# A change to a kernel

A Trainium2 kernel in raw Bass. Each change is traced through the code before it is run; then its result is given, and at the end why.

## The inputs

From the reference program:

~~~python
kernel_name = 'mk_perceiver_d1_seqx_r2_c2c347'
~~~

The reference program's inputs, by name, type and shape:

~~~text
x: float32 [8, 128, 512]
ctx_768: float32 [8, 2048, 384]
L0_xattn_Wq: float32 [512, 512]
L0_xattn_Wk: float32 [384, 512]
L0_xattn_Wv: float32 [384, 512]
L0_xattn_Wo: float32 [512, 512]
L0_xattn_bo: float32 [512]
L0_attn_Wq: float32 [512, 512]
L0_attn_bq: float32 [512]
L0_attn_Wk: float32 [512, 512]
L0_attn_bk: float32 [512]
L0_attn_Wv: float32 [512, 512]
L0_attn_bv: float32 [512]
L0_ffn_w1: float32 [2048, 512]
L0_ffn_b1: float32 [2048]
L0_ffn_w2: float32 [512, 2048]
L0_ffn_b2: float32 [512]
~~~

## The kernel

This version passes the check below. Parts that the changes do not touch are left out, as marked.

~~~python
import concourse.bass as bass
from concourse import mybir
from contextlib import ExitStack
F32 = mybir.dt.float32
F32R = mybir.dt.float32r
F16 = mybir.dt.float16
BF16 = mybir.dt.bfloat16
F8 = mybir.dt.float8e4
ALU = mybir.AluOpType
ACT = mybir.ActivationFunctionType
AX = mybir.AxisListType.X
RMAX = bass.bass_isa.ReduceOp.max
P = 128
B, T, D = 8, 128, 512
S, DC = 2048, 384
HEADS, DH = 8, 64
PAIRS = HEADS // 2
QUARTERS = 4
QW = S // QUARTERS
JT = QW // P
NJ = S // P
CC = DC // P
DCH = D // P
H = 4 * D
HC = H // P
VW = 2 * DH + 2
# ... lines 27 to 31 left out
def place(nc, base, spec):
    out = {}
    for name, shape, dt in spec:
        size = mybir.dt.size(dt)
        for n in shape[1:]:
            size *= n
        out[name] = nc.alloc_sbuf_tensor_at(name, shape, dt, offset=base)
        base += (size + 31) // 32 * 32
    return out, base
def perceiver_kernel(nc, x, ctx_t, xwq, xwk, xwv, xwo, xbo, awq, abq, awk, abk, awv, abv,
                     w1_t, b1, w2_t, b2, out):
    base0 = (nc.sbuf_base + 63) // 64 * 64
    keep, base = place(nc, base0, [
# ... lines 45 to 52 left out
    early, late_base = place(nc, base, [
# ... lines 54 to 58 left out
    va, l1_base = place(nc, late_base, [("v", [P, NJ, HEADS, VW], F16)])
    first, end0 = place(nc, l1_base, [
        ("x_in", [P, B, D], F32), ("xt_h", [P, DCH, B * T], F32R), ("xt_l", [P, DCH, B * T], F32R),
        ("wq_raw", [P, DCH, D], F32), ("wq_h", [P, DCH, D], F32R), ("wq_l", [P, DCH, D], F32R),
    ])
    cross, end1 = place(nc, l1_base, [
        ("st0", [P, NJ, 2 * T], F32), ("st1", [P, NJ, 2 * T], F32),
        ("p_h", [P, NJ, 2 * T], F16), ("p_l", [P, NJ, 2 * T], F16),
        ("k_h", [P, 2, QW], F32R), ("k_l", [P, 2, QW], F32R),
        ("qd_h", [P, PAIRS, 2 * T], F32R), ("qd_l", [P, PAIRS, 2 * T], F32R),
# ... lines 69 to 97 stand in the diff
    (x_in, xt_h, xt_l, wq_raw, wq_h, wq_l) = first.values()
# ... lines 99 to 110 stand in the diff
        def psum(name, shape):
            return ctx.enter_context(nc.psum_tensor(name, shape, F32))
        def sem(name):
            return ctx.enter_context(nc.semaphore(name))
        kv_ps = [psum(f"kv_ps{i}", [P, 512]) for i in range(2)]
        s_ps = [psum(f"s_ps{i}", [P, 1024]) for i in range(2)]
        o_ps = [psum(f"o_ps{i}", [P, 512]) for i in range(2)]
        t_bank = [s_ps[i // 2][:, 512 * (i % 2):512 * (i % 2) + 512] for i in range(4)]
        const_ready = sem("const_ready")
        small_landed = sem("small_landed")
        x_landed = [sem(f"x_landed{r}") for r in range(B)]
        wq_landed = [sem(f"wq_landed{c}") for c in range(DCH)]
# ... lines 123 to 134 left out
        raw_landed = [sem(f"raw_landed{c}") for c in range(CC)]
        raw_scaled = sem("raw_scaled")
        raw_hi = sem("raw_hi")
        raw_split = sem("raw_split")
# ... lines 139 to 146 left out
        s_staged = sem("s_staged")
# ... lines 148 to 154 left out
        p_ready = sem("p_ready")
        pv_done = sem("pv_done")
        o_copied = sem("o_copied")
# ... lines 158 to 166 stand in the diff
        xb_ready = sem("xb_ready")
        acc_filled = sem("acc_filled")
        acc_copied = sem("acc_copied")
        x1_ready = sem("x1_ready")
        ln_step = sem("ln_step")
        xn2_ready = sem("xn2_ready")
        x1n_ready = sem("x1n_ready")
        mm2_filled = sem("mm2_filled")
        mm2_copied_a = sem("mm2_copied_a")
        mm2_copied_v = sem("mm2_copied_v")
        logit_filled = sem("logit_filled")
        logit_masked = sem("logit_masked")
# ... lines 179 to 182 left out
        read_filled = sem("read_filled")
        x2_ready = sem("x2_ready")
        raw3_landed = [sem(f"raw3_landed{i}") for i in range(4)]
        raw4_landed = [sem(f"raw4_landed{i}") for i in range(2)]
        w1_hi = sem("w1_hi")
        w1_split = sem("w1_split")
        w2_q8 = sem("w2_q8")
        w2_ready = sem("w2_ready")
        b2_f16 = sem("b2_f16")
        b2_ready = sem("b2_ready")
        h_filled = sem("h_filled")
        h_q8 = sem("h_q8")
        h_ready = sem("h_ready")
# ... lines 196 to 200 left out
        def nq(b, p, q):
            return 16 * b + 4 * p + q
# ... lines 203 to 206 left out
        def k_at(b, p, q):
            return QUARTERS + q if opening(b, p) else 2 * nq(b, p, q) + 1
        def v_bank(b, p, q):
            return kv_ps[q % 2 if opening(b, p) else 0]
        def k_bank(b, p, q):
            return kv_ps[q % 2 if opening(b, p) else 1]
# ... lines 213 to 218 stand in the diff
            j = 8 * (p % 2) + 2 * q
            return slice(j, j + 2), slice(4 * (p // 2), 4 * (p // 2) + 4)
        @block.sync
        def _(sp):
            def load_raw(c, src, g_at):
                if not (isinstance(g_at, int) and g_at == 0):
                    sp.wait_ge(raw_split, 3 * g_at + c - 2)
                sp.dma_start(raw[:, c, :], src).then_inc(raw_landed[c], 16)
            for c in range(DCH):
                sp.dma_start(wq_raw[:, c, :], xwq[c * P:(c + 1) * P, :]).then_inc(wq_landed[c], 16)
            for c in range(CC):
                load_raw(c, xwv[c * P:(c + 1) * P, :], WV_GROUP)
            for q in range(QUARTERS):
                if ctx_group(0, q) == WK_GROUP + 1:
                    for c in range(CC):
                        load_raw(c, xwk[c * P:(c + 1) * P, :], WK_GROUP)
                for c in range(CC):
                    load_raw(c, ctx_t[0, q, c], ctx_group(0, q))
            with sp.Fori(1, B) as b:
# ... lines 238 to 261 stand in the diff
            sp.wait_ge(out_stored, 16 * B)
        @block.tensor
        def _(pe):
            def three_passes(acc, lefts, rights, n):
                (lh, ll), (rh, rl) = lefts, rights
                todo = [(lh, rh, c) for c in range(n)] + [(ll, rh, c) for c in range(n)] + [(lh, rl, c) for c in range(n)]
                for i, (a, m, c) in enumerate(todo):
                    mm = pe.matmul(acc, a(c), m(c), start=(i == 0), stop=(i == len(todo) - 1))
                return mm
            def k_quarter(b, p, q):
                if opening(b, p):
                    pe.wait_ge(raw_split, 3 * max(ctx_group(b, q), WK_GROUP) + 3)
                elif p == 0 and q:
                    pe.wait_ge(raw_split, 3 * ctx_group(b, q) + 3)
                pe.wait_ge(kv_split, k_at(b, p, q) - 1)
                cols = slice(p * P, p * P + P)
                three_passes(k_bank(b, p, q)[:, :],
                             (lambda c: wk_h[:, c, cols], lambda c: wk_l[:, c, cols]),
                             (lambda c: ctx_h[:, q, c, :], lambda c: ctx_l[:, q, c, :]), CC).then_inc(kv_filled, 1)
            def v_tiles(b, p, q):
                if p == 0 and q % 2 == 0 and (opening(b, p) or q == 0):
                    pe.wait_ge(raw_split, 3 * ctx_group(b, q // 2) + 3)
# ... lines 284 to 287 left out
                for j in (tiles.start, tiles.start + 1):
                    rows = slice(j % JT * P, j % JT * P + P)
                    half = (j - tiles.start) * 256
                    mm = three_passes(v_bank(b, p, q)[:, half:half + 256],
# ... lines 292 to 368 left out
                stage(b + 1, 1)
            stage(B - 1, 2)
            stage(B - 1, 3)
# ... lines 372 to 407 stand in the diff
                    else:
                        pe.wait_ge(mm2_copied_v, copied_v)
                acc = t_bank[i % 4]
                if what < 2:
                    cols, rows = slice(t * P, t * P + P), slice(half * 512, half * 512 + 512)
                    mm = three_passes(acc, (lambda c: w_h[1 + what][:, c, cols], lambda c: w_l[1 + what][:, c, cols]),
                                      (lambda c: at_h[:, c, rows], lambda c: at_l[:, c, rows]), DCH)
                else:
                    rows = slice((4 * half + t) * P, (4 * half + t) * P + P)
                    mm = three_passes(acc, (lambda c: at_h[:, c, rows], lambda c: at_l[:, c, rows]),
                                      (lambda c: w_h[3][:, c, :], lambda c: w_l[3][:, c, :]), DCH)
                mm.then_inc(mm2_filled, 1)
            def logits(b):
                pe.wait_ge(mm2_copied_a, 8 * (b // 4) + 8)
# ... lines 422 to 428 stand in the diff
                mm.then_inc(logit_filled, 1)
            def read(b):
                pe.wait_ge(probn_ready, b + 1)
# ... lines 432 to 472 stand in the diff
                mm.then_inc(y_filled, 1)
        @block.scalar
        def _(act):
            for r in range(B):
                act.dma_start(x_in[:, r, :], x[r]).then_inc(x_landed[r], 16)
            for row, src in ((bo_row, xbo), (bv_row, abv), (b2_row, b2)):
                act.dma_start(row[:, :], src.rearrange("(a n) -> a n", a=1).broadcast_to([P, D]))\
                    .then_inc(small_landed, 16)
            for col, src in ((bq_col, abq), (bk_col, abk), (b1_col, b1)):
                act.dma_start(col[:, :], src).then_inc(small_landed, 16)
# ... lines 483 to 490 left out
            def stage_scores(b, p, q):
                act.wait_ge(s_filled, nq(b, p, q) + 1)
                act.activation(st[p % 2][:, JT * q:JT * q + JT, :],
                               s_ps[q % 2][:, :].rearrange("p (j i) -> p j i", j=JT), ACT.Copy).then_inc(s_staged, 1)
            def exps(b, p, q):
                act.wait_ge(sub_done, nq(b, p, q) + 1)
                t = st[p % 2][:, JT * q:JT * q + JT, :]
                act.activation(t, t, ACT.Exp, scale=SCALE, bias=SHIFT).then_inc(exp_done, 1)
            def weights_high(b, p, q):
                act.wait_ge(exp_done, nq(b, p, q) + 1)
                if not (isinstance(b, int) and b == 0 and p == 0):
                    act.wait_ge(pv_done, nq(b, p, q) - 3)
                act.activation(p_h[:, JT * q:JT * q + JT, :], st[p % 2][:, JT * q:JT * q + JT, :], ACT.Copy)\
                    .then_inc(ph_act, 1)
# ... lines 505 to 511 left out
            def o_copy(b, p):
                act.wait_ge(pv_done, nq(b, p, 3) + 1)
                act.activation(o_raw[:, p % 2, :, :], o_ps[p % 2][:, 0:2 * VW].rearrange("p (h d) -> p h d", h=2),
                               ACT.Copy).then_inc(o_copied, 1)
# ... lines 516 to 569 left out
            with act.Fori(0, B - 1) as b:
                stage(b, 2)
                stage(b, 3)
                stage(b + 1, 0)
# ... lines 574 to 598 stand in the diff
                dst, col = ((q2, bq_col), (k2, bk_col))[what]
                act.activation(dst[:, t, half * 512:half * 512 + 512], t_bank[i % 4], ACT.Identity,
                               bias=col[:, t:t + 1]).then_inc(mm2_copied_a, 1)
            def prob_exp(b):
                act.wait_ge(nmax_ready, b + 1)
                if b >= 2:
# ... lines 605 to 627 stand in the diff
                dve.wait_ge(raw_landed[c], 16 * g_at + 16)
                src = raw[:, c, :]
                if scale is not None:
                    dve.tensor_scalar(src, src, scale, None, ALU.mult).then_inc(raw_scaled, 1)
                    dve.wait_ge(raw_scaled, c + 1)
                dve.tensor_copy(dst, src).then_inc(raw_hi, 1)
            def raw_low(hi, lo, c, i):
                dve.wait_ge(raw_hi, i + 1)
                dve.tensor_tensor(lo, raw[:, c, :], f32(hi), ALU.subtract).then_inc(raw_split, 1)
# ... lines 637 to 645 left out
            def v_low(b, p, q):
                dve.wait_ge(kv_hi, v_at(b, p, q) + 1)
                tiles, heads = v_rows_of(p, q)
                dve.tensor_tensor(v[:, tiles, heads, DH + 1:2 * DH + 1],
                                  v_bank(b, p, q)[:, :].rearrange("p (j h d) -> p j h d", j=2, d=DH),
                                  v[:, tiles, heads, 0:DH], ALU.subtract).then_inc(kv_split, 1)
# ... lines 652 to 656 left out
            def maximum(b, p):
                half_maximum(b, p, 1)
                dve.wait_ge(half_done, 2 * (4 * b + p) + 2)
                dve.tensor_tensor(part_max[:, p % 2, :], half_max[:, 0, :], half_max[:, 1, :], ALU.max)\
                    .then_inc(part_done, 1)
            def subtract(b, p, q):
                if q == 0:
                    dve.wait_ge(max_done, 4 * b + p + 1)
                t = st[p % 2][:, JT * q:JT * q + JT, :]
                m = row_max[:, p % 2, :].rearrange("p (a i) -> p a i", a=1).broadcast_to([P, JT, 2 * T])
                dve.tensor_tensor(t, t, m, ALU.subtract).then_inc(sub_done, 1)
            def weights_high(b, p, q):
                dve.wait_ge(exp_done, nq(b, p, q) + 1)
                if not (isinstance(b, int) and b == 0 and p == 0):
                    dve.wait_ge(pv_done, nq(b, p, q) - 3)
                dve.tensor_copy(p_h[:, JT * q:JT * q + JT, :], st[p % 2][:, JT * q:JT * q + JT, :]).then_inc(ph_dve, 1)
# ... lines 673 to 705 left out
            def turned_low_x(r):
                dve.wait_ge(xt_hi, r + 1)
                rows = slice(r * P, r * P + P)
                dve.tensor_tensor(xt_l[:, :, rows], t_bank[r % 4].rearrange("p (c n) -> p c n", c=DCH),
                                  f32(xt_h[:, :, rows]), ALU.subtract).then_inc(xt_ready, 1)
# ... lines 711 to 726 left out
            for c in range(CC):
                raw_high(wk_h[:, c, :], c, WK_GROUP)
                dve.wait_ge(raw_split, 3 * ctx_group(0, 0) + 3)
                raw_low(wk_h[:, c, :], wk_l[:, c, :], c, 3 * WK_GROUP + c)
            for q in range(1, QUARTERS):
                ctx_high(0, q)
            for q in range(QUARTERS):
                v_low(0, 0, q)
# ... lines 735 to 743 stand in the diff
                last_batch = isinstance(b, int) and b == B - 1
                for q in range(QUARTERS):
                    if q == 1 and (begun or p >= 1):
                        maximum(*prev)
                    if q == 2 and (begun or p >= 1):
                        subtract(*prev, 0)
# ... lines 750 to 776 left out
            with dve.Fori(0, B - 1) as b:
                stage(b, 2)
                stage(b, 3)
                stage(b + 1, 0)
# ... lines 781 to 822 stand in the diff
                dve.tensor_tensor(v2[:, 4 * half + t, :], t_bank[i % 4], bv_row[:, :], ALU.add).then_inc(mm2_copied_v, 1)
            def mask_logits(b):
                dve.wait_ge(logit_filled, b + 1)
                if b >= 2:
                    dve.wait_ge(prob_ready, b - 1)
                dve.tensor_tensor(logit[:, b % 2, :], kv_ps[0][:, 0:T], causal[:, :], ALU.add).then_inc(logit_masked, 1)
                dve.wait_ge(logit_masked, b + 1)
                dve.tensor_reduce(nmax[:, b:b + 1], logit[:, b % 2, :], AX, ALU.max, negate=True).then_inc(nmax_ready, 1)
            def prob_norm(b):
                dve.wait_ge(prob_ready, b + 1)
                dve.reciprocal(prec[:, b:b + 1], psum_row[:, b:b + 1]).then_inc(prec_ready, 1)
                dve.wait_ge(prec_ready, b + 1)
                if b >= 2:
                    dve.wait_ge(read_filled, b - 1)
                dve.tensor_scalar(probn[:, b % 2, :], prob[:, b % 2, :], prec[:, b:b + 1], D ** -0.5,
                                  ALU.mult, ALU.mult).then_inc(probn_ready, 1)
            def add_read(b):
# ... lines 840 to 888 stand in the diff
                    dve.wait_ge(y_ready, r - 1)
                dve.tensor_tensor(y16[:, r % 2, :], o_ps[r % 2][:, :], b2_row[:, :], ALU.add).then_inc(y_q16, 1)
        @block.gpsimd
        def _(pool):
            pool.memset(ident[:, :], 0.0).then_inc(const_ready, 1)
# ... lines 894 to 896 left out
            pool.affine_select(out=ident[:, :], in_=ident[:, :], compare_op=ALU.not_equal, fill=1.0,
                               base=0, pattern=[[-1, P]], channel_multiplier=1).then_inc(const_ready, 1)
            pool.affine_select(out=causal[:, :], in_=causal[:, :], compare_op=ALU.is_ge, fill=MASKED,
                               base=0, pattern=[[1, P]], channel_multiplier=-1).then_inc(const_ready, 1)
            pool.memset(v[:, :, :, DH:DH + 1], 1.0).then_inc(v_ones, 1)
            pool.memset(v[:, :, :, VW - 1:VW], 0.0).then_inc(v_ones, 1)
            def inverse_root(var, root, power, i):
                pool.tensor_scalar(root, var, EPS, None, ALU.add).then_inc(eps_added, 1)
                pool.wait_ge(eps_added, i + 1)
                pool.tensor_tensor(root, root, power, ALU.pow).then_inc(rstd_ready, 1)
            def raw_low(hi, lo, c, i):
                pool.wait_ge(raw_hi, i + 1)
                pool.tensor_tensor(lo, raw[:, c, :], f32(hi), ALU.subtract).then_inc(raw_split, 1)
# ... lines 910 to 912 left out
            def all_max(b, p):
                pool.wait_ge(part_done, 4 * b + p + 1)
                pool.tensor_tensor(token[:, :], exponent[:, 0:1], exponent[:, 0:1], ALU.add)
                pool.partition_all_reduce(row_max[:, p % 2, :], part_max[:, p % 2, :], P, RMAX).then_inc(max_done, 1)
            def weights_low(b, p, q):
                if q < 2:
                    pool.wait_ge(ph_act, 2 * (4 * b + p) + q + 1)
                else:
                    pool.wait_ge(ph_dve, 2 * (4 * b + p) + q - 1)
                t = slice(JT * q, JT * q + JT)
                pool.tensor_tensor(p_l[:, t, :], st[p % 2][:, t, :], p_h[:, t, :], ALU.subtract).then_inc(p_ready, 1)
# ... lines 924 to 926 left out
            def x_inverse_deviation(half):
                rows = slice(4 * half, 4 * half + 4)
# ... lines 929 to 956 left out
            with pool.Fori(0, B - 1) as b:
                stage(b, 2)
                stage(b, 3)
                stage(b + 1, 0)
# ... lines 961 to 996 stand in the diff
def kernel(**inputs):
    import numpy as np
    import concourse.bacc as bacc
    from concourse.bass_utils import run_bass_kernel_spmd
    a = {k: np.asarray(t) for k, t in inputs.items()}
    columns = lambda t: np.ascontiguousarray(t.reshape(-1, P).T)
# ... lines 1003 to 1022 left out
~~~

## The check

Each version is built for the chip and then run in the instruction-level simulator with its race detector on. The run must end, and the outputs must be finite and agree with the reference within bounds. A version can fail by a data race, a semaphore race, a deadlock, NaN or inf, wrong values, a read of memory that it has not written, or a refusal by the build. The simulator fills memory that was never written with NaN and refuses most reads of bytes that still belong to an earlier tile. The race detector takes semaphore waits and drains, with what follows from them, as order. Queue order serves between TensorE's matmuls and transposes, except in the row-tile case below; on another engine it does not order a compute instruction's write after an earlier compute instruction's read, whatever the distance. It also counts as data races, when nothing orders them, two engines on one PSUM bank and 32-partition quadrant, reads included; two matmuls from different row tiles of one tiling mode into one bank and quadrant; and two Pool instructions in which different Q7 cores both read or both write the same 16 partitions, the cores being counted from each operand's start partition. A wait on an engine's compute instruction covers its earlier compute instructions. Most reads of SBUF or PSUM bytes last written under another tensor's name are refused, padding included.

## Change 1, to the kernel above

~~~diff
--- before.py
+++ after.py
@@ -69,29 +69,38 @@
         ("half_max", [P, 2, 2 * T], F32), ("part_max", [P, 2, 2 * T], F32), ("row_max", [P, 2, 2 * T], F32),
         ("o_raw", [P, 2, 2, VW], F32),
     ])
-    selfw, end2 = place(nc, base, [
+    proj, proj_end = place(nc, base, [
         ("wo_h", [P, DCH, D], F32R), ("wo_l", [P, DCH, D], F32R),
+        ("ot_h", [P, DCH, B * T], F32R), ("ot_l", [P, DCH, B * T], F32R),
+    ])
+    raw_base = base + 2 * QUARTERS * CC * QW * 4
+    assert proj_end <= raw_base
+    resid, resid_end = place(nc, raw_base + CC * QW * 4, [
+        ("xr", [P, B, D], F32), ("raw3", [P, 4, DCH, P], F32),
+    ])
+    assert resid_end <= late_base
+    turned, turned_end = place(nc, late_base, [("at_h", [P, DCH, B * T], F32R), ("at_l", [P, DCH, B * T], F32R)])
+    assert turned_end <= l1_base
+    selfa, end3 = place(nc, l1_base, [
         ("aq_h", [P, DCH, D], F32R), ("aq_l", [P, DCH, D], F32R),
         ("ak_h", [P, DCH, D], F32R), ("ak_l", [P, DCH, D], F32R),
         ("av_h", [P, DCH, D], F32R), ("av_l", [P, DCH, D], F32R),
-        ("raw2", [P, 3, D], F32),
-    ])
-    assert end2 <= late_base
-    last, end3 = place(nc, late_base, [
-        ("xr", [P, B, D], F32), ("at_h", [P, DCH, B * T], F32R), ("at_l", [P, DCH, B * T], F32R),
-        ("q2", [P, DCH, B * T], F32), ("k2", [P, DCH, B * T], F32), ("v2", [P, B, D], F32),
+        ("v2", [P, B, D], F32),
         ("logit", [P, 2, T], F32), ("prob", [P, 2, T], F32), ("probn", [P, 2, T], F32),
         ("nmax", [P, B], F32), ("psum_row", [P, B], F32), ("prec", [P, B], F32),
     ])
-    ffn, end4 = place(nc, base, [
-        ("w1_h", [P, 4, DCH, P], F32R), ("w1_l", [P, 4, DCH, P], F32R), ("raw3", [P, 4, DCH, P], F32),
+    wo_size = 4 * DCH * D
+    qk, qk_end = place(nc, base + 2 * wo_size, [("q2", [P, DCH, B * T], F32), ("k2", [P, DCH, B * T], F32)])
+    assert qk_end <= raw_base
+    ffn1, ffn1_end = place(nc, base, [("w1_h", [P, 4, DCH, P], F32R), ("w1_l", [P, 4, DCH, P], F32R)])
+    assert ffn1_end <= base + 2 * wo_size
+    hidden, _ = place(nc, base + 2 * wo_size, [("hq", [P, HC, B * T], BF16)])
+    ffn2, _ = place(nc, l1_base, [
         ("w2_b", [P, HC, D], BF16), ("raw4", [P, 2, D], F32), ("w2_8", [P, 2, D], F8),
         ("h_8", [P, 2, D], F8), ("y16", [P, 2, D], F16),
     ])
-    assert end4 <= late_base
-    hq = nc.alloc_sbuf_tensor_at("hq", [P, HC, B * T], BF16, offset=late_base + 3 * 16384)
     assert max(end0, end1, end3) <= nc.sbuf_usable_end, (end0, end1, end3)
-    g = {**keep, **early, **va, **first, **cross, **selfw, **last, **ffn}
+    g = {**keep, **early, **va, **first, **cross, **proj, **resid, **turned, **selfa, **qk, **ffn1, **hidden, **ffn2}
     (q_then_o, ident, causal, bo_row, bv_row, b2_row, bq_col, bk_col, b1_col, b2_half, stats, mean_var, rstd, exponent, token) = keep.values()
     (ctx_h, ctx_l, raw, wk_h, wk_l, wv_h, wv_l) = early.values()
     v = g["v"]
@@ -99,12 +108,12 @@
     st = [g["st0"], g["st1"]]
     p_h, p_l, k_h, k_l, qd_h, qd_l = (g[n] for n in ("p_h", "p_l", "k_h", "k_l", "qd_h", "qd_l"))
     half_max, part_max, row_max, o_raw = (g[n] for n in ("half_max", "part_max", "row_max", "o_raw"))
-    raw2 = g["raw2"]
     w_h = [g["wo_h"], g["aq_h"], g["ak_h"], g["av_h"]]
     w_l = [g["wo_l"], g["aq_l"], g["ak_l"], g["av_l"]]
     w_dram = [xwo, awq, awk, awv]
-    (xr, at_h, at_l, q2, k2, v2, logit, prob, probn, nmax, psum_row, prec) = last.values()
-    (w1_h, w1_l, raw3, w2_b, raw4, w2_8, h_8, y16) = ffn.values()
+    xr, raw3, ot_h, ot_l, at_h, at_l, q2, k2, v2 = (g[n] for n in ("xr", "raw3", "ot_h", "ot_l", "at_h", "at_l", "q2", "k2", "v2"))
+    logit, prob, probn, nmax, psum_row, prec = (g[n] for n in ("logit", "prob", "probn", "nmax", "psum_row", "prec"))
+    w1_h, w1_l, hq, w2_b, raw4, w2_8, h_8, y16 = (g[n] for n in ("w1_h", "w1_l", "hq", "w2_b", "raw4", "w2_8", "h_8", "y16"))
     def f32(ap):
         return ap.bitcast(F32)
     with ExitStack() as ctx:
@@ -158,9 +167,6 @@
         o_step = sem("o_step")
         o_ready = sem("o_ready")
         xr_landed = [sem(f"xr_landed{r}") for r in range(B)]
-        raw2_landed = [sem(f"raw2_landed{i}") for i in range(3)]
-        raw2_hi = sem("raw2_hi")
-        raw2_split = sem("raw2_split")
         tr_filled = sem("tr_filled")
         tr_hi = sem("tr_hi")
         tr_split = sem("tr_split")
@@ -213,6 +219,19 @@
         WV_GROUP, WK_GROUP = 0, 2
         def ctx_group(b, q):
             return (1, 3, 4, 5)[q] if isinstance(b, int) and b == 0 else 4 * b + 2 + q
+        def weight_slot(i):
+            return i % CC, ctx_group(B - 1, QUARTERS) + i // CC
+        def weight_split_count(i):
+            c, g_at = weight_slot(i)
+            return CC * g_at + c + 1
+        turns = [(0, r) for r in range(B - 1)] + [(1, 0), (1, 1), (0, B - 1)] + [(1, r) for r in range(2, B)] + \
+            [(2, r) for r in range(B)]
+        def turn_at(what, r):
+            return turns.index((what, r))
+        def turn_bank(what, r):
+            return kv_ps[1 if what == 2 and r < 4 else turn_at(what, r) % 2]
+        def hidden_tile(m):
+            return 4 * (m // 8) + m % 4, m % 8 // 4
         def before(b, p, back=1):
             return (b, p - back) if p >= back else (b - 1, p - back + PAIRS)
         def v_rows_of(p, q):
@@ -238,24 +257,33 @@
                 for q in range(QUARTERS):
                     for c in range(CC):
                         load_raw(c, ctx_t[b, q, c], ctx_group(b, q))
+            def load_weight(i):
+                c, g_at = weight_slot(i)
+                load_raw(c, w_dram[i // 4][(i % 4) * P:(i % 4 + 1) * P, :], g_at)
+            for i in range(3):
+                load_weight(i)
             sp.wait_ge(kv_filled, k_at(B - 1, 3, 3) + 1)
-            for i in range(16):
-                if i >= 3:
-                    sp.wait_ge(raw2_split, i - 2)
-                sp.dma_start(raw2[:, i % 3, :], w_dram[i // 4][(i % 4) * P:(i % 4 + 1) * P, :])\
-                    .then_inc(raw2_landed[i % 3], 16)
-                if i == 3:
-                    sp.wait_ge(o_ready, B * PAIRS)
-                    for r in range(B):
-                        sp.dma_start(xr[:, r, :], x[r]).then_inc(xr_landed[r], 16)
-            sp.wait_ge(mm2_filled, 24)
-            for i in range(HC):
+            for r in range(4):
+                sp.dma_start(xr[:, r, :], x[r]).then_inc(xr_landed[r], 16)
+            load_weight(3)
+            for r in range(4, B):
+                sp.dma_start(xr[:, r, :], x[r]).then_inc(xr_landed[r], 16)
+            for i in range(4, 16):
+                load_weight(i)
+            def load_w1(i):
                 if i >= 4:
                     sp.wait_ge(w1_split, i - 3)
                 sp.dma_start(raw3[:, i % 4, :, :], w1_t[i]).then_inc(raw3_landed[i % 4], 16)
+            def load_w2(i):
                 if i >= 2:
                     sp.wait_ge(w2_q8, i - 1)
                 sp.dma_start(raw4[:, i % 2, :], w2_t[i * P:(i + 1) * P, :]).then_inc(raw4_landed[i % 2], 16)
+            for i in range(8):
+                load_w1(i)
+            sp.wait_ge(mm2_filled, 24)
+            due = [(8 * (i // 4) - 11.5 + i % 4, load_w1, i) for i in range(8, HC)] + [(2 * i - 3, load_w2, i) for i in range(HC)]
+            for _, load, i in sorted(due, key=lambda d: d[0]):
+                load(i)
             for r in range(B):
                 sp.wait_ge(y_ready, r + 1)
                 sp.dma_start(out[r], xr[:, r, :]).then_inc(out_stored, 16)
@@ -372,36 +400,43 @@
             s_quarter(B - 1, 3, 3)
             for q in (1, 2, 3):
                 pv_quarter(B - 1, 2, q)
-            for q in range(QUARTERS):
-                pv_quarter(B - 1, 3, q)
-            def transposes(i, src):
-                if i >= 2:
-                    pe.wait_ge(tr_split, i - 1)
+            def turn(what, r):
+                at = turn_at(what, r)
+                if what == 0:
+                    pe.wait_ge(o_ready, PAIRS * r + PAIRS)
+                elif what == 1:
+                    pe.wait_ge(xn2_ready, r + 1)
+                else:
+                    pe.wait_ge(xn2_ready, B + r + 1)
+                if what == 2 and r < 4:
+                    pe.wait_ge(tr_split, at)
+                elif what == 2 and r == 4:
+                    pe.wait_ge(logit_masked, B)
+                elif at >= 2:
+                    pe.wait_ge(tr_split, at - 1)
                 for c in range(DCH):
-                    mm = pe.transpose(kv_ps[i % 2][:, c * P:c * P + P], src[:, i % B, c * P:c * P + P], ident[:, :])
+                    mm = pe.transpose(turn_bank(what, r)[:, c * P:c * P + P], q_then_o[:, r, c * P:c * P + P], ident[:, :])
                 mm.then_inc(tr_filled, 1)
-            pe.wait_ge(o_ready, B * PAIRS)
-            for r in range(B):
-                transposes(r, q_then_o)
-            pe.wait_ge(raw2_split, 4)
-            for r in range(B):
-                pe.wait_ge(tr_split, r + 1)
-                if r >= 2:
-                    pe.wait_ge(x1_ready, r - 1)
+            def project_out(r):
+                pe.wait_ge(tr_split, turn_at(0, r) + 1)
+                if r < 2:
+                    pe.wait_ge(s_staged, nq(B - 1, 3, 2) + 1)
+                elif r < 4:
+                    pe.wait_ge(s_staged, nq(B - 1, 3, 3) + 1)
+                else:
+                    pe.wait_ge(x1_ready, r - 3)
+                if r == 0:
+                    pe.wait_ge(raw_split, weight_split_count(3))
                 rows = slice(r * P, r * P + P)
-                three_passes(o_ps[r % 2][:, :], (lambda c: at_h[:, c, rows], lambda c: at_l[:, c, rows]),
+                three_passes(t_bank[r % 4], (lambda c: ot_h[:, c, rows], lambda c: ot_l[:, c, rows]),
                              (lambda c: w_h[0][:, c, :], lambda c: w_l[0][:, c, :]), DCH).then_inc(acc_filled, 1)
-                if r >= 2:
-                    pe.wait_ge(xn2_ready, r - 1)
-                    transposes(B + r - 2, q_then_o)
-            for r in (6, 7):
-                pe.wait_ge(xn2_ready, r + 1)
-                transposes(B + r, q_then_o)
             def project(i):
                 half, what, t = i // 12, i % 12 // 4, i % 4
-                pe.wait_ge(raw2_split, 4 * what + 8)
-                pe.wait_ge(tr_split, B + 4 * half + 4)
-                if i >= 4:
+                pe.wait_ge(raw_split, weight_split_count(4 * what + 7))
+                pe.wait_ge(tr_split, turn_at(1, 4 * half + 3) + 1)
+                if i < 4:
+                    pe.wait_ge(x1_ready, 5 + i)
+                else:
                     copied_a, copied_v = 8 * ((i - 4) // 12) + min((i - 4) % 12 + 1, 8), 4 * ((i - 4) // 12) + (i - 4) % 12 - 7
                     if (i - 4) % 12 < 8:
                         pe.wait_ge(mm2_copied_a, copied_a)
@@ -422,7 +457,7 @@
                 if b >= 1:
                     pe.wait_ge(logit_masked, b)
                 else:
-                    pe.wait_ge(tr_split, 2 * B)
+                    pe.wait_ge(tr_split, turn_at(1, B - 1) + 1)
                 rows = slice(b * P, b * P + P)
                 for c in range(DCH):
                     mm = pe.matmul(kv_ps[0][:, 0:T], k2[:, c, rows], q2[:, c, rows], start=(c == 0), stop=(c == DCH - 1))
@@ -432,41 +467,75 @@
                 pe.wait_ge(mm2_copied_v, b + 1)
                 if b >= 2:
                     pe.wait_ge(x2_ready, b - 1)
+                pe.matmul(o_ps[b % 2][:, :], probn[:, b % 2, :], v2[:, b, :], start=True, stop=True).then_inc(read_filled, 1)
+            def hidden_product(m):
+                i, half = hidden_tile(m)
+                pe.wait_ge(w1_split, i + 1)
+                pe.wait_ge(tr_split, turn_at(2, 4 * half + 3) + 1)
+                if m >= 4:
+                    pe.wait_ge(h_q8, m - 3)
                 else:
-                    pe.wait_ge(x1_ready, B)
-                pe.matmul(o_ps[b % 2][:, :], probn[:, b % 2, :], v2[:, b, :], start=True, stop=True).then_inc(read_filled, 1)
-            for i in range(12):
+                    pe.wait_ge(mm2_copied_v, 5 + m)
+                rows = slice(half * 512, half * 512 + 512)
+                three_passes(t_bank[m % 4], (lambda c: w1_h[:, i % 4, c, :], lambda c: w1_l[:, i % 4, c, :]),
+                             (lambda c: at_h[:, c, rows], lambda c: at_l[:, c, rows]), DCH).then_inc(h_filled, 1)
+            for r in range(B - 1):
+                turn(0, r)
+            project_out(0)
+            project_out(1)
+            for q in range(QUARTERS):
+                pv_quarter(B - 1, 3, q)
+                if q < 3:
+                    project_out(q + 2)
+            turn(1, 0)
+            turn(1, 1)
+            project_out(5)
+            turn(0, B - 1)
+            turn(1, 2)
+            project_out(6)
+            turn(1, 3)
+            project_out(7)
+            for i in range(4):
+                turn(1, 4 + i)
                 project(i)
-            for i in range(12, 24):
+            for i in range(4, 13):
                 project(i)
-                if i % 3 == 2:
-                    logits(i // 3 - 4)
-                    if i >= 15:
-                        read(i // 3 - 5)
-            for b in range(4, B):
-                logits(b)
-                read(b - 1)
-            read(B - 1)
-            pe.wait_ge(logit_masked, B)
-            for r in range(B):
-                pe.wait_ge(xn2_ready, B + r + 1)
-                transposes(2 * B + r, q_then_o)
-            for i in range(HC):
-                pe.wait_ge(w1_split, i + 1)
-                for half in range(2):
-                    m = 2 * i + half
-                    if i == 0:
-                        pe.wait_ge(tr_split, 2 * B + 4 * half + 4)
-                    if m >= 4:
-                        pe.wait_ge(h_q8, m - 3)
-                    rows = slice(half * 512, half * 512 + 512)
-                    three_passes(t_bank[m % 4], (lambda c: w1_h[:, i % 4, c, :], lambda c: w1_l[:, i % 4, c, :]),
-                                 (lambda c: at_h[:, c, rows], lambda c: at_l[:, c, rows]), DCH).then_inc(h_filled, 1)
-            pe.wait_ge(h_ready, 2 * HC)
+            logits(0)
+            for i in range(13, 16):
+                project(i)
+                logits(i - 12)
+                read(i - 13)
+            project(16)
+            read(3)
+            for i in range(17, 20):
+                project(i)
+                turn(2, i - 17)
+            project(20)
+            logits(4)
+            turn(2, 3)
+            for i in range(21, 24):
+                project(i)
+                logits(i - 16)
+                read(i - 17)
+            hidden_product(0)
+            read(7)
+            hidden_product(1)
+            turn(2, 4)
+            turn(2, 5)
+            hidden_product(2)
+            turn(2, 6)
+            hidden_product(3)
+            turn(2, 7)
+            for m in range(4, 2 * HC):
+                hidden_product(m)
             pe.wait_ge(w2_ready, HC)
             for r in range(B):
+                if r % 4 == 0:
+                    pe.wait_ge(h_ready, 2 * HC - 4 + r)
                 if r >= 2:
                     pe.wait_ge(y_q16, r - 1)
+                else:
+                    pe.wait_ge(x2_ready, B)
                 for i in range(HC):
                     mm = pe.matmul(o_ps[r % 2][:, :], hq[:, i, r * P:r * P + P], w2_b[:, i, :],
                                    start=(i == 0), stop=(i == HC - 1))
@@ -574,25 +643,11 @@
                 stage(b + 1, 1)
             stage(B - 1, 2)
             stage(B - 1, 3)
-            stage_scores(B - 1, 3, 3)
-            o_copy(B - 1, 2)
-            for q in range(QUARTERS):
-                exps(B - 1, 3, q)
-                if q < 2:
-                    weights_high(B - 1, 3, q)
-            o_copy(B - 1, 3)
-            def turned_high(i):
-                act.wait_ge(tr_filled, i + 1)
-                if B <= i < 2 * B:
-                    act.wait_ge(acc_filled, i - B + 1)
-                if 2 * B <= i:
-                    act.wait_ge(mm2_filled, 24)
-                r = i % B
-                act.activation(at_h[:, :, r * P:r * P + P], kv_ps[i % 2][:, :].rearrange("p (c n) -> p c n", c=DCH),
+            def turned_high(what, r):
+                act.wait_ge(tr_filled, turn_at(what, r) + 1)
+                dst = ot_h if what == 0 else at_h
+                act.activation(dst[:, :, r * P:r * P + P], turn_bank(what, r)[:, :].rearrange("p (c n) -> p c n", c=DCH),
                                ACT.Copy).then_inc(tr_hi, 1)
-            for i in range(2 * B):
-                turned_high(i)
-            act.wait_ge(small_landed, 96)
             def q_or_k(i):
                 half, what, t = i // 12, i % 12 // 4, i % 4
                 act.wait_ge(mm2_filled, i + 1)
@@ -605,23 +660,52 @@
                     act.wait_ge(probn_ready, b - 1)
                 act.activation(prob[:, b % 2, :], logit[:, b % 2, :], ACT.Exp, bias=nmax[:, b:b + 1],
                                accum_out=psum_row[:, b:b + 1]).then_inc(prob_ready, 1)
-            for i in range(8):
-                q_or_k(i)
-            for i in range(12, 20):
-                q_or_k(i)
-                if i in (15, 18):
-                    prob_exp((i - 15) // 3)
-            for b in range(2, B):
-                prob_exp(b)
-            for i in range(2 * B, 3 * B):
-                turned_high(i)
-            for m in range(2 * HC):
-                i, half = m // 2, m % 2
+            def hidden_round(m):
+                i, half = hidden_tile(m)
                 act.wait_ge(h_filled, m + 1)
                 if m >= 2:
                     act.wait_ge(h_ready, m - 1)
                 act.activation(h_8[:, m % 2, :], t_bank[m % 4], ACT.Relu, bias=b1_col[:, i:i + 1],
                                saturate=False).then_inc(h_q8, 1)
+            stage_scores(B - 1, 3, 3)
+            o_copy(B - 1, 2)
+            for r in range(3):
+                turned_high(0, r)
+            exps(B - 1, 3, 0)
+            turned_high(0, 3)
+            exps(B - 1, 3, 1)
+            weights_high(B - 1, 3, 0)
+            turned_high(0, 4)
+            exps(B - 1, 3, 2)
+            weights_high(B - 1, 3, 1)
+            turned_high(0, 5)
+            exps(B - 1, 3, 3)
+            turned_high(0, 6)
+            o_copy(B - 1, 3)
+            for turned_at in range(B - 1, B + 5):
+                turned_high(*turns[turned_at])
+            act.wait_ge(small_landed, 96)
+            for i in range(4):
+                q_or_k(i)
+                if i < 3:
+                    turned_high(1, 5 + i)
+            for i in range(4, 8):
+                q_or_k(i)
+            for i in range(12, 16):
+                q_or_k(i)
+                prob_exp(i - 12)
+            q_or_k(16)
+            for i in range(17, 20):
+                q_or_k(i)
+                turned_high(2, i - 17)
+            prob_exp(4)
+            turned_high(2, 3)
+            for b in range(5, B):
+                prob_exp(b)
+            for m in range(2 * HC):
+                hidden_round(m)
+                for r in {1: (4, 5), 2: (6,), 3: (7,)}.get(m, ()):
+                    turned_high(2, r)
         @block.vector
         def _(dve):
             def raw_high(dst, c, g_at, scale=None):
@@ -735,9 +819,14 @@
             dve.wait_ge(qd_zero, 2)
             for p in range(PAIRS):
                 q_low(0, p)
-            def w_high(i):
-                dve.wait_ge(raw2_landed[i % 3], 16 * (i // 3) + 16)
-                dve.tensor_copy(w_h[i // 4][:, i % 4, :], raw2[:, i % 3, :]).then_inc(raw2_hi, 1)
+            def split_weight(i):
+                if i in (4, 8):
+                    dve.wait_ge(p_ready, nq(B - 1, 1 + i // 4, 3) + 1)
+                if i == 12:
+                    dve.wait_ge(pv_done, nq(B - 1, 3, 3) + 1)
+                (c, g_at), hi, lo = weight_slot(i), w_h[i // 4][:, i % 4, :], w_l[i // 4][:, i % 4, :]
+                raw_high(hi, c, g_at)
+                raw_low(hi, lo, c, CC * g_at + c)
             def stage(b, p):
                 prev, prev2 = before(b, p), before(b, p, 2)
                 begun = not (isinstance(b, int) and b == 0)
@@ -781,42 +870,29 @@
                 stage(b + 1, 1)
             stage(B - 1, 2)
             stage(B - 1, 3)
-            maximum(B - 1, 3)
-            for q in range(QUARTERS):
-                subtract(B - 1, 3, q)
-            o_norm(B - 1, 2)
-            weights_high(B - 1, 3, 2)
-            weights_high(B - 1, 3, 3)
-            for i in range(4):
-                w_high(i)
-            o_norm(B - 1, 3)
-            def turned_low(i):
-                dve.wait_ge(tr_hi, i + 1)
-                rows = slice(i % B * P, i % B * P + P)
-                dve.tensor_tensor(at_l[:, :, rows], kv_ps[i % 2][:, :].rearrange("p (c n) -> p c n", c=DCH),
-                                  f32(at_h[:, :, rows]), ALU.subtract).then_inc(tr_split, 1)
-            def norm(i, ready, n):
+            def turned_low(what, r):
+                at = turn_at(what, r)
+                dve.wait_ge(tr_hi, at + 1)
+                rows = slice(r * P, r * P + P)
+                hi, lo = (ot_h, ot_l) if what == 0 else (at_h, at_l)
+                dve.tensor_tensor(lo[:, :, rows], turn_bank(what, r)[:, :].rearrange("p (c n) -> p c n", c=DCH),
+                                  f32(hi[:, :, rows]), ALU.subtract).then_inc(tr_split, 1)
+            def row_moments(i):
                 r = i % B
-                dve.wait_ge(ready, n)
                 dve.bn_stats(stats[:, r, :], xr[:, r, :]).then_inc(ln_step, 1)
                 dve.wait_ge(ln_step, i + 1)
                 dve.bn_aggr(mean_var[:, r, :], stats[:, r, :]).then_inc(var_ready, 1)
+            def norm(i):
+                r = i % B
                 dve.wait_ge(rstd_ready, i + 3)
                 dve.tensor_scalar(q_then_o[:, r, :], xr[:, r, :], mean_var[:, r, 0:1], rstd[:, r:r + 1],
                                   ALU.subtract, ALU.mult).then_inc(xn2_ready, 1)
-            for i in range(B):
-                turned_low(i)
-            for r in range(B):
+            def residual(r):
                 dve.wait_ge(acc_filled, r + 1)
                 dve.wait_ge(xb_ready, r + 1)
-                dve.tensor_tensor(xr[:, r, :], o_ps[r % 2][:, :], xr[:, r, :], ALU.add).then_inc(x1_ready, 1)
-                norm(r, x1_ready, r + 1)
-                if r >= 1:
-                    turned_low(B + r - 1)
-                if r % 2:
-                    for i in range(4 + 3 * (r // 2), 7 + 3 * (r // 2)):
-                        w_high(i)
-            turned_low(2 * B - 1)
+                dve.tensor_tensor(xr[:, r, :], t_bank[r % 4], xr[:, r, :], ALU.add).then_inc(x1_ready, 1)
+                dve.wait_ge(x1_ready, r + 1)
+                row_moments(r)
             def v_rows(i):
                 half, t = i // 12, i % 4
                 dve.wait_ge(mm2_filled, i + 1)
@@ -840,49 +916,103 @@
                 dve.wait_ge(read_filled, b + 1)
                 dve.wait_ge(x1n_ready, b + 1)
                 dve.tensor_tensor(xr[:, b, :], o_ps[b % 2][:, :], xr[:, b, :], ALU.add).then_inc(x2_ready, 1)
+                dve.wait_ge(x2_ready, b + 1)
+                row_moments(B + b)
+            def w1_high(i):
+                dve.wait_ge(raw3_landed[i % 4], 16 * (i // 4) + 16)
+                if i >= 4:
+                    dve.wait_ge(h_filled, 8 * (i // 4 - 1) + 5 + i % 4)
+                else:
+                    dve.wait_ge(acc_filled, B)
+                dve.tensor_copy(w1_h[:, i % 4, :, :], raw3[:, i % 4, :, :]).then_inc(w1_hi, 1)
+            def w2_round(i):
+                dve.wait_ge(raw4_landed[i % 2], 16 * (i // 2) + 16)
+                dve.tensor_copy(w2_8[:, i % 2, :], raw4[:, i % 2, :], saturate=False).then_inc(w2_q8, 1)
+                dve.wait_ge(w2_q8, i + 1)
+                dve.tensor_copy(w2_b[:, i, :], w2_8[:, i % 2, :]).then_inc(w2_ready, 1)
+            maximum(B - 1, 3)
+            for i in range(3):
+                split_weight(i)
+            turned_low(0, 0)
+            subtract(B - 1, 3, 0)
+            turned_low(0, 1)
+            subtract(B - 1, 3, 1)
+            turned_low(0, 2)
+            subtract(B - 1, 3, 2)
+            turned_low(0, 3)
+            subtract(B - 1, 3, 3)
+            split_weight(3)
+            turned_low(0, 4)
+            weights_high(B - 1, 3, 2)
+            turned_low(0, 5)
+            weights_high(B - 1, 3, 3)
+            turned_low(0, 6)
+            o_norm(B - 1, 2)
+            residual(0)
+            for r in range(1, 5):
+                residual(r)
+                norm(r - 1)
+            o_norm(B - 1, 3)
+            turned_low(1, 0)
+            turned_low(1, 1)
+            for i in range(4, 6):
+                split_weight(i)
+            residual(5)
+            norm(4)
+            turned_low(0, 7)
+            turned_low(1, 2)
+            for i in range(6, 8):
+                split_weight(i)
+            residual(6)
+            norm(5)
+            turned_low(1, 3)
+            residual(7)
+            norm(6)
+            turned_low(1, 4)
+            norm(7)
+            for i in range(8, 16):
+                if i < 11:
+                    turned_low(1, i - 3)
+                split_weight(i)
             dve.wait_ge(small_landed, 96)
             dve.tensor_copy(b2_half[:, :], b2_row[:, :]).then_inc(b2_f16, 1)
             dve.wait_ge(b2_f16, 1)
             dve.tensor_copy(b2_row[:, :], b2_half[:, :]).then_inc(b2_ready, 1)
             for i in range(8, 12):
                 v_rows(i)
+                w1_high(i - 8)
             for b in range(4):
                 mask_logits(b)
                 prob_norm(b)
                 if b >= 1:
                     add_read(b - 1)
-            for i in range(20, 24):
-                v_rows(i)
-            for b in range(4, B):
+                    norm(B + b - 1)
+            add_read(3)
+            norm(B + 3)
+            for r in range(3):
+                turned_low(2, r)
+            v_rows(20)
+            mask_logits(4)
+            prob_norm(4)
+            turned_low(2, 3)
+            for b in range(5, B):
+                v_rows(16 + b)
                 mask_logits(b)
                 prob_norm(b)
                 add_read(b - 1)
-                norm(B + b - 4, x2_ready, b - 3)
-            add_read(B - 1)
-            for b in range(4, B):
-                norm(B + b, x2_ready, b + 1)
-            for i in range(2 * B, 3 * B):
-                turned_low(i)
-            def w1_high(i):
-                dve.wait_ge(raw3_landed[i % 4], 16 * (i // 4) + 16)
-                if i >= 4:
-                    dve.wait_ge(h_filled, 2 * (i - 4) + 2)
-                dve.tensor_copy(w1_h[:, i % 4, :, :], raw3[:, i % 4, :, :]).then_inc(w1_hi, 1)
-            def w2_round(i):
-                dve.wait_ge(raw4_landed[i % 2], 16 * (i // 2) + 16)
-                dve.tensor_copy(w2_8[:, i % 2, :], raw4[:, i % 2, :], saturate=False).then_inc(w2_q8, 1)
-                dve.wait_ge(w2_q8, i + 1)
-                dve.tensor_copy(w2_b[:, i, :], w2_8[:, i % 2, :]).then_inc(w2_ready, 1)
-            for i in range(4):
-                w1_high(i)
-                w2_round(i)
+                norm(B + b - 1)
+            add_read(7)
+            norm(B + 7)
             for m in range(2 * HC):
-                i, half = m // 2, m % 2
+                i, half = hidden_tile(m)
                 dve.wait_ge(h_q8, m + 1)
                 dve.tensor_copy(hq[:, i, half * 512:half * 512 + 512], h_8[:, m % 2, :]).then_inc(h_ready, 1)
+                for r in {1: (4, 5), 2: (6,), 3: (7,)}.get(m, ()):
+                    turned_low(2, r)
                 if half and i + 4 < HC:
                     w1_high(i + 4)
-                    w2_round(i + 4)
+                if m % 2:
+                    w2_round(m // 2)
             for r in range(B):
                 dve.wait_ge(y_filled, r + 1)
                 if r >= 2:
@@ -961,36 +1091,37 @@
                 stage(b + 1, 1)
             stage(B - 1, 2)
             stage(B - 1, 3)
-            all_max(B - 1, 3)
-            for q in range(QUARTERS):
-                weights_low(B - 1, 3, q)
-            def w_low(i):
-                pool.wait_ge(raw2_hi, i + 1)
-                pool.tensor_tensor(w_l[i // 4][:, i % 4, :], raw2[:, i % 3, :], f32(w_h[i // 4][:, i % 4, :]),
-                                   ALU.subtract).then_inc(raw2_split, 1)
-            for i in range(4):
-                w_low(i)
-            pool.wait_ge(small_landed, 96)
-            for r in range(B):
+            def add_bias(r):
                 pool.wait_ge(xr_landed[r], 16)
                 pool.tensor_tensor(xr[:, r, :], xr[:, r, :], bo_row[:, :], ALU.add).then_inc(xb_ready, 1)
             def inverse_deviation(i):
                 r = i % B
                 pool.wait_ge(var_ready, i + 1)
                 inverse_root(mean_var[:, r, 1:2], rstd[:, r:r + 1], exponent[:, 0:1], i + 2)
-            for r in range(B):
-                inverse_deviation(r)
+            def add_norm(r):
                 pool.wait_ge(xn2_ready, r + 1)
                 pool.tensor_tensor(xr[:, r, :], xr[:, r, :], q_then_o[:, r, :], ALU.add).then_inc(x1n_ready, 1)
-                if r % 2:
-                    for i in range(4 + 3 * (r // 2), 7 + 3 * (r // 2)):
-                        w_low(i)
-            for i in range(B, 2 * B):
-                inverse_deviation(i)
-            for i in range(HC):
+            def w1_low(i):
                 pool.wait_ge(w1_hi, i + 1)
                 pool.tensor_tensor(w1_l[:, i % 4, :, :], raw3[:, i % 4, :, :], f32(w1_h[:, i % 4, :, :]),
                                    ALU.subtract).then_inc(w1_split, 1)
+            all_max(B - 1, 3)
+            pool.wait_ge(small_landed, 96)
+            add_bias(0)
+            for q in range(QUARTERS):
+                weights_low(B - 1, 3, q)
+            inverse_deviation(0)
+            for r in range(1, B):
+                add_bias(r)
+                inverse_deviation(r)
+            for r in range(B):
+                add_norm(r)
+            for i in range(4):
+                w1_low(i)
+            for i in range(B, 2 * B):
+                inverse_deviation(i)
+            for i in range(4, HC):
+                w1_low(i)
             for r in range(B):
                 pool.wait_ge(y_q16, r + 1)
                 pool.tensor_tensor(xr[:, r, :], xr[:, r, :], y16[:, r % 2, :], ALU.add).then_inc(y_ready, 1)
~~~

### Trace

1. Hunks in order.
 - SBUF plan: `proj`, `resid`, `turned`, `selfa`, `qk`, `ffn1`, `hidden`, `ffn2` replace `selfw`, `last`, `ffn`; `raw2` goes.
 - Semaphores: `raw2_*` removed. Helpers added: `weight_slot`, `turns`, `turn_bank`, `hidden_tile`.
 - SP: weights go through `raw`; `xr`, w1 and w2 loads are reordered.
 - PE: `turn`, `project_out` (now `t_bank`), `project`, `hidden_product`, new interleave.
 - ACT, DVE, Pool: matching tails. DVE now makes the low half of the weights.

2. Space, from `base`. `ctx_h` and `ctx_l` are 24576 bytes each, so `raw_base` is +49152; `raw` takes 6144 and four wk/wv tensors of 6144 bring `late_base` to +79872. `proj` is 8192+8192+16384+16384 = 49152, exactly `raw_base`. `resid` is 16384+8192 = 24576 from +55296, exactly `late_base`. `turned` is 32768 against v's 33280. `selfa` is 49152+16384+3072+96 = 68704, below `cross` at 73760 and `first` at 73728. Every assertion holds.

3. Are the wk/wv bytes and `ctx` free when overwritten? `xr` and `raw3` loads follow `sp.wait_ge(kv_filled, k_at(B - 1, 3, 3) + 1)`: nq = 127, so 256, the last K product, which covers earlier PE reads. `wo_h` lies on `ctx_h`; DVE writes it after `maximum(B - 1, 3)`. The wait inside `half_maximum` is left out, but its data are the staged last scores, which PE computes after all K and V products. `ot_h`/`ot_l` are written after `tr_filled`, later still on PE.

4. The `raw` ring: weight 0 is c=0, g=34. `load_raw` waits for `raw_split` 100, the split of group 33 c=0. Weight 3 waits 103 = `weight_split_count(0)`. Weight 15 is c=0, g=39 and waits 115, weight 12's count. Could Pool and DVE increments of `raw_split` mix? Pool's last is at most the 102nd, and PE needed all 102 before the last batch's last products, which DVE follows through the scores. DVE alone makes 103 onward.

5. The `cross` bytes. `aq` covers `st0`, `ak` covers `st1`, `av` covers `p_h`/`p_l`. `split_weight` waits at i=4 for p_ready of pair 2 (st0's last reader), at i=8 for pair 3, at i=12 for the last `pv_done`. `v2` covers k/qd and is written after `mm2_filled` 9, behind the score matmuls on PE. `logit`, `prob`, `probn` and `nmax` cover `half_max` and `part_max`, whose readers precede `max_done`, which DVE waits for in `subtract`.

6. `at_h` covers `v`. The first `turn(1, 0)` follows `pv_quarter(B - 1, 3, 3)` on PE, and ACT waits on its `tr_filled`, so v is dead. `q2`/`k2` cover `ot_h`/`ot_l`: `project(0)` comes after `project_out(7)`, and `q_or_k(0)` waits `mm2_filled` 1. `hq` covers q2/k2: the first cast follows `hidden_product(0)`, issued after `logits(7)`. `w1_h` covers `wo_h`: `acc_filled` B closes it. w2 buffers cover aq and `ak_h`; their loads follow `mm2_filled` 24, and `h_8` follows `h_filled` 1.

7. Turn order: index 7 is (1,0), 8 (1,1), 9 (0,7), 10 to 15 (1,2) to (1,7), 16 to 23 (2,r). PE issues exactly this. ACT does 0 to 6, then `turns[7..12]`, then (1,5) to (1,7), then (2,r). DVE does (0,0) to (0,6), (1,0), (1,1), (0,7), (1,2) and so on. All three agree.

8. PSUM `kv_ps`: at ≥ 2 waits `tr_split` at−1, the previous user of that bank. (2,0) to (2,3) all use bank 1 and wait `tr_split` ≥ at, so each sees its predecessor read; bank 0 then serves logits, with `logits(0)` behind `tr_split` 16. (2,4) at 20 uses bank 0 behind `logit_masked` 8; (2,5) at 21 uses bank 1 behind 20, covering (2,3); (2,6) waits 21, (2,7) waits 22. The first two turns have no `tr_split` wait, but the last score needs `k_l`, subtracted out of the other bank after V's; the exact wait in `s_quarter` is in left-out lines.

9. `t_bank`: projections 0 and 1 wait staging of quarter 2, 2 and 3 of quarter 3, r ≥ 4 wait `x1_ready` r−3. `project(0..3)` wait `x1_ready` 5 to 8; `project(12)` waits v count 1, `project(16)` a count 9. `hidden_product(0..3)` wait v counts 5 to 8, the readers of projects 20 to 23. `read(0)` lost its `x1_ready` wait: `o_ps` was last read by `o_copy`, and `turn(0, 7)` waits `o_ready` 32 from `o_norm(7,3)`, which consumes that copy. The output product waits `x2_ready` B.

10. Deadlock over the first tail. `turn(0,2)` needs `turned_low(0,0)`, which DVE does before subtract 0. ACT's `turned_high(0,3)` after exp 0 needs turn (0,3) and `turned_low(0,1)`, before subtract 1. `turned_low(0,5)` needs ACT past weights 1, already fed. `project_out(4)` needs residual 0, then pv 3 lets `o_copy(7,3)` go. DVE's residual 4 needs `acc_filled` 5, issued before pv 3. Pool does bias 0, the low weights, deviation 0, bias 1, matching residual r / norm r−1. `turn(0,7)` needs `turned_low(1,0)`, after `o_norm(7,3)`. No cycle.

11. Middle: `turned_low(1,5)` at i=8 needs ACT past `q_or_k(0)`, and `project(0)` needs weights up to 7, split earlier. `norm(8)` needs Pool past `w1_low(3)`, with `w1_high(3)` before it. `turned_low(2,0)` needs `q_or_k(17)`, PE needs only a count 10. `logits(4)` needs a count 16, which ACT reaches before `turned_high(2,2)`. `add_read(7)` needs `read(7)` after `hidden_product(0)`, whose `tr_split` 20 is `turned_low(2,3)`, done earlier.

12. Hidden layer: m=0..3 are i=0..3 half 0, m=4..7 the same i half 1, m=8 is i=4, m=31 is i=15. `w1_high(4)` runs at m=4 and waits `h_filled` 5, the last use of its slot; `w1_high(15)` at m=23 waits 24. m ≥ 4 waits `tr_split` 24 from turns done by m=3. The sorted SP loads: w1(8) due 4.5 needs the split at m=4; w2(j) due 2j−3 needs w2 round j−2 at m=2j−3. Each is due before it is consumed, so SP never blocks on a later step. Output r=0 waits `h_ready` 28 (half 0 ends at m=27), r=4 waits 32.

13. Same-engine write after read on DVE. `w2_8` slot reuse two rounds later: DVE's h_ready at m=2j−2 gates ACT round 2j, whose `h_q8` DVE awaits before round j. `stats` and `mean_var` row 0 for `row_moments(8)`: `x1n_ready` from Pool follows `xn2_ready` of norm 0. `q_then_o` row 7 is rewritten after `acc_filled` 8, behind `turn(0,7)`; `norm(8)` is behind `turn(1,0)` and Pool's add.

14. Operands: Pool touches only SBUF. Each matmul stays within one 2 KiB bank, as the Trainium skill's PSUM page demands; concurrent engines sit on different banks by steps 8 and 9.

15. No fault appears. The riskiest new access is ACT's `at_h` write over `v`, closed by `turn(1, 0)` standing after the last `pv_quarter` and by the `tr_filled` wait. The remaining doubt lies in left-out score waits. The forecast is a pass.

Verdict before the run: it passes the check (chance of passing: 88 in 100).

### Result

The version passed the check.

## Why change 1 passed

A near version deadlocked:

~~~text
DeadlockException: Deadlock detected!
simulate(): machine quiescent with 18 timeline(s) still parked — deadlock:
  core 0 I-329: parked on SemWait { wait: SyncWait { sync_type: semaphore, id: 190, ant_name: Some("w2_q8"), wait_mode: sem_ge_imm, wait_value: Some(3), wait_reg: None }, receive_overhead_ns: 0 }
  core 0 I-3499: parked on SemWait { wait: SyncWait { sync_type: semaphore, id: 189, ant_name: Some("w1_split"), wait_mode: sem_ge_imm, wait_value: Some(6), wait_reg: None }, receive_overhead_ns: 12 }
[cut]
~~~

From that version to this one:

~~~diff
--- before.py
+++ after.py
@@ -271,14 +271,18 @@
             for i in range(4, 16):
                 load_weight(i)
-            for i in range(4):
-                sp.dma_start(raw3[:, i, :, :], w1_t[i]).then_inc(raw3_landed[i], 16)
-            sp.wait_ge(mm2_filled, 24)
-            for i in range(HC):
+            def load_w1(i):
                 if i >= 4:
                     sp.wait_ge(w1_split, i - 3)
-                    sp.dma_start(raw3[:, i % 4, :, :], w1_t[i]).then_inc(raw3_landed[i % 4], 16)
+                sp.dma_start(raw3[:, i % 4, :, :], w1_t[i]).then_inc(raw3_landed[i % 4], 16)
+            def load_w2(i):
                 if i >= 2:
                     sp.wait_ge(w2_q8, i - 1)
                 sp.dma_start(raw4[:, i % 2, :], w2_t[i * P:(i + 1) * P, :]).then_inc(raw4_landed[i % 2], 16)
+            for i in range(8):
+                load_w1(i)
+            sp.wait_ge(mm2_filled, 24)
+            due = [(8 * (i // 4) - 11.5 + i % 4, load_w1, i) for i in range(8, HC)] + [(2 * i - 3, load_w2, i) for i in range(HC)]
+            for _, load, i in sorted(due, key=lambda d: d[0]):
+                load(i)
             for r in range(B):
                 sp.wait_ge(y_ready, r + 1)
~~~

The likeliest break is the SP queue. Its waits block every later load, so the step that meets a wait must not need a load queued behind that wait. With `hidden_tile`, DVE needs w1 tiles 4 to 7 at m = 4 to 7, while `w2_round(m // 2)` comes only at odd m.

The near version alternated w1(i) and w2(i). Its w2(4) waits for `w2_q8` 3, the value in the message. That count comes from `w2_round(2)`, which DVE runs at m = 5 after `w1_high(5)`. `w1_high(5)` needs w1(5), queued on SP behind w2(4). This closes the cycle. The other printed wait, `w1_split` 6, is likely PE at `hidden_product(9)`, where i = 5. The message does not print DVE's wait.

Here `for i in range(8): load_w1(i)` issues w1(5) before any w2 load, and w1(4) to w1(7) wait only for splits 1 to 4. The sort then gives w2(0) to w2(3), w1(8), w2(4), w1(9): w1(8) waits for the split begun at m = 4, w2(4) for the rounding at m = 5. The rule comes from the code.

The earlier kernel alternated too. Its DVE ran `w1_high` and `w2_round` in pairs, the first four before the hidden loop, so the orders matched.

The trace in hindsight. Step 12 decided it: w2(j) needs round j−2 at m = 2j−3, and w1(8) the split at m = 4, which recounts correctly. It did not walk w1(4) to w1(7), the loads that the near version held back.

Step 12 is false in "m ≥ 4 waits `tr_split` 24": that holds for half 1 only. Products m = 8 to 11, like every half-0 product, wait for `turn_at(2, 3) + 1` = 20. No harm follows, since PE passed the 24 at m = 4.

Steps 2, 3, 4 and 8 leaned partly on left-out lines: sizes of early tensors, the waits behind the last scores, and who increments `raw_split`. The pass settles those doubts for the simulator; the chip was not run.

To carry over. When a consumer loop is reordered, list the loads on a single waiting DMA queue in issue order. For each wait, check that the step meeting it needs no load queued behind it.
